# A change to a kernel

A Trainium2 kernel in Tile for eight cores. Each change is traced through the code before it is run; then its result is given, and at the end why.

## The inputs

From the reference program:

~~~python
kernel_name = 'mk_seq_preln_d1_jaxref_r4_292138'
_drawn_inputs = setup_float32
def setup_float32(seed: int=0):
    np.random.seed(seed)
    _w = jnp.asarray
    def _L0_attn_setup():
        import jax, jax.numpy as jnp
        import numpy as np
        DIM = 256
        N_HEADS = 16
        HEAD_DIM = DIM // N_HEADS
        D_LATENT = 64
        B, T = (1, 1024)
        key = jax.random.key(0)
        ks = jax.random.split(key, 6)
        s = 0.02
        return {'x': jax.random.normal(ks[0], (B, T, DIM), dtype=jnp.float32), 'W_DKV': jax.random.normal(ks[1], (DIM, D_LATENT), dtype=jnp.float32) * s, 'W_UK': jax.random.normal(ks[2], (D_LATENT, DIM), dtype=jnp.float32) * s, 'W_UV': jax.random.normal(ks[3], (D_LATENT, DIM), dtype=jnp.float32) * s, 'W_UQ': jax.random.normal(ks[4], (DIM, DIM), dtype=jnp.float32) * s, 'W_O': jax.random.normal(ks[5], (DIM, DIM), dtype=jnp.float32) * s}
    _L0_attn_in = _L0_attn_setup()
    def _L0_ffn_setup():
        import jax, jax.numpy as jnp
        import numpy as np
        D_MODEL = 256
        D_FF = 512
        NUM_EXPERTS = 8
        TOP_K = 2
        BATCH, SEQ = (2, 512)
        key = jax.random.key(0)
        ks = jax.random.split(key, 5)
        s = 0.02
        x = jax.random.normal(ks[0], (BATCH, SEQ, D_MODEL), jnp.float32)
        Wr = jax.random.normal(ks[1], (D_MODEL, NUM_EXPERTS), jnp.float32) * s
        temp = jnp.ones((1,), jnp.float32)
        W1 = jax.random.normal(ks[2], (NUM_EXPERTS, D_MODEL, 2 * D_FF), jnp.float32) * s
        b1 = jnp.zeros((NUM_EXPERTS, 2 * D_FF), jnp.float32)
        W2 = jax.random.normal(ks[3], (NUM_EXPERTS, D_FF, D_MODEL), jnp.float32) * s
        b2 = jnp.zeros((NUM_EXPERTS, D_MODEL), jnp.float32)
        return {'x': x, 'Wr': Wr, 'temp': temp, 'W1': W1, 'b1': b1, 'W2': W2, 'b2': b2}
    _L0_ffn_in = _L0_ffn_setup()
    _d = {'L0_attn_x': _L0_attn_in['x'], 'L0_attn_W_DKV': _L0_attn_in['W_DKV'], 'L0_attn_W_UK': _L0_attn_in['W_UK'], 'L0_attn_W_UV': _L0_attn_in['W_UV'], 'L0_attn_W_UQ': _L0_attn_in['W_UQ'], 'L0_attn_W_O': _L0_attn_in['W_O'], 'L0_ffn_Wr': _L0_ffn_in['Wr'], 'L0_ffn_temp': _L0_ffn_in['temp'], 'L0_ffn_W1': _L0_ffn_in['W1'], 'L0_ffn_b1': _L0_ffn_in['b1'], 'L0_ffn_W2': _L0_ffn_in['W2'], 'L0_ffn_b2': _L0_ffn_in['b2']}
    _x0 = _d['L0_attn_x']
    _d['L0_attn_x'] = jax.random.normal(jax.random.fold_in(jax.random.key(0), 1), (4, 1024, 256), dtype=_x0.dtype)
    del _x0
    return _d
def setup_float32(seed=0):
    import zlib
    import numpy as np
    out = dict(_drawn_inputs(seed))
    spreads = {'L0_ffn_b1': (0.0, 0.8), 'L0_ffn_b2': (0.0, 0.8)}
    factors = {'L0_attn_W_DKV': 8.0,
     'L0_attn_W_UK': 8.0,
     'L0_attn_W_UV': 8.0,
     'L0_attn_W_UQ': 8.0,
     'L0_attn_W_O': 8.0,
     'L0_ffn_W1': 3.029,
     'L0_ffn_W2': 3.007}
    for name, (base, spread) in spreads.items():
        noise = np.random.default_rng([zlib.crc32(name.encode()), seed]).standard_normal(out[name].shape)
        drawn = base * np.exp(spread * noise) if base else spread * noise
        out[name] = jnp.asarray(drawn.astype(out[name].dtype))
    for name, factor in factors.items():
        out[name] = (out[name] * factor).astype(out[name].dtype)
    return out
def setup_inputs():
    return {k: jnp.asarray(v).astype(jnp.bfloat16) for k, v in setup_float32(0).items()}
~~~

## The kernel

This version passes the check below.

~~~python
import numpy as np
import ml_dtypes
import concourse.bass as bass
from concourse import mybir
BF = mybir.dt.bfloat16
F32 = mybir.dt.float32
F16 = mybir.dt.float16
ACTF = mybir.ActivationFunctionType
ALU = mybir.AluOpType
AX = mybir.AxisListType
PSUM = bass.MemoryType.PSUM
ALL = [list(range(8))]
C = 112
NE = 8
SHIFT = 20.0
BIG = 1.0
def input_shard_spec():
    return {"L0_attn_x": (("core_a", "core_b"), None, None)}
def _constants():
    bf = ml_dtypes.bfloat16
    ident = np.eye(128)
    tri = np.triu(np.ones((128, 128)), 1)
    ones = np.ones((128, 128))
    iota = np.broadcast_to(np.arange(C)[None, :, None], (128, C, NE)).reshape(128, C * NE)
    sel = (np.arange(128)[:, None, None] == np.arange(4)[None, :, None]) * np.ones((1, 1, C))
    packed = np.concatenate([ident, tri, ones, iota, sel.reshape(128, 4 * C)], axis=1).astype(bf)
    k = np.arange(128)[None, :, None]
    q = 2 * np.arange(64)[None, None, :] + np.arange(2)[:, None, None]
    keep = (k <= q)
    return packed, ident.astype(np.float16), np.concatenate([keep, keep], axis=2).astype(bf)
def kernel(tc, ins, outs):
    nc = tc.nc
    x = ins["L0_attn_x"]
    out = outs[0]
    packed_np, ident_np, mask_np = _constants()
    packed_d = nc.inline_tensor(packed_np, name="packed_consts")
    ident_d = nc.inline_tensor(ident_np, name="ident_consts")
    mask_d = nc.inline_tensor(mask_np, name="causal_masks")
    ET = mybir.EngineType
    with (
        tc.tile_pool(name="const", bufs=1) as cp,
        tc.tile_pool(name="big", bufs=1) as bp,
        tc.tile_pool(name="work", bufs=2) as wp,
        tc.tile_pool(name="prob", bufs=6) as pp,
        tc.tile_pool(name="s_ps", bufs=1, space=PSUM) as sps,
        tc.tile_pool(name="c_ps", bufs=1, space=PSUM) as cps,
        tc.tile_pool(name="m_ps", bufs=3, space=PSUM) as mps,
        tc.manual_schedule(engines={ET.PE, ET.Activation, ET.DVE, ET.Pool, ET.SP}),
    ):
        x_all = bp.tile([128, 8, 256], BF, name="x_all")
        xo = bp.tile([128, 4, 256], BF, name="xo")
        xv = x[0].rearrange("(t p) d -> p t d", p=128)
        nc.sync.dma_start(out=x_all[:, 0:2, :], in_=xv[:, 0:2, :])
        ident16 = cp.tile([128, 128], F16, name="ident16")
        nc.scalar.dma_start(out=ident16[:], in_=ident_d[:, :])
        nc.sync.dma_start(out=x_all[:, 2:4, :], in_=xv[:, 2:4, :])
        wdkv = cp.tile([128, 2, 64], BF, name="wdkv")
        nc.scalar.dma_start(out=wdkv[:], in_=ins["L0_attn_W_DKV"].rearrange("(c p) n -> p c n", p=128))
        wuq = cp.tile([128, 2, 256], BF, name="wuq")
        nc.sync.dma_start(out=wuq[:], in_=ins["L0_attn_W_UQ"].rearrange("(c p) n -> p c n", p=128))
        wuk = cp.tile([64, 256], BF, name="wuk")
        nc.sync.dma_start(out=wuk[:], in_=ins["L0_attn_W_UK"][:, :])
        wuv = cp.tile([64, 256], BF, name="wuv")
        nc.sync.dma_start(out=wuv[:], in_=ins["L0_attn_W_UV"][:, :])
        nc.sync.dma_start(out=x_all[:, 4:8, :], in_=xv[:, 4:8, :])
        half = nc.sync.partition_id() % 2
        half_pe = nc.tensor.partition_id() % 2
        mask = cp.tile([128, 128], BF, name="mask")
        nc.sync.dma_start(out=mask[:], in_=mask_d[bass.ds(half, 1), :, :])
        consts = cp.tile([128, packed_np.shape[1]], BF, name="consts")
        nc.sync.dma_start(out=consts[:], in_=packed_d[:, :])
        ident = consts[:, 0:128]
        tri = consts[:, 128:256]
        ones = consts[:, 256:384]
        iota = consts[:, 384:384 + C * NE].rearrange("p (c e) -> p c e", e=NE)
        sel = consts[:, 384 + C * NE:384 + C * NE + 4 * C].rearrange("p (a c) -> p a c", c=C)
        xv2 = x[0].rearrange("(T p h) d -> h p T d", p=128, h=2)
        nc.sync.dma_start(out=xo[:], in_=xv2[bass.ds(half, 1), :, :, :])
        wo = cp.tile([128, 2, 256], BF, name="wo")
        wo_src = ins["L0_attn_W_O"].rearrange("(t r a d) n -> t a r d n", t=2, a=2, d=16)
        for t in range(2):
            for a in range(2):
                nc.sync.dma_start(out=wo[64 * a:64 * a + 64, t, :], in_=wo_src[t, a])
        wr = cp.tile([128, 2, 8], BF, name="wr")
        nc.sync.dma_start(out=wr[:], in_=ins["L0_ffn_Wr"].rearrange("(c p) n -> p c n", p=128))
        temp = cp.tile([128, 1], BF, name="temp")
        nc.sync.dma_start(out=temp[:], in_=ins["L0_ffn_temp"][None, :].to_broadcast([128, 1]))
        w1 = bp.tile([128, NE, 2, 1024], BF, name="w1")
        w2 = bp.tile([128, NE, 4, 256], BF, name="w2")
        b1p = cp.tile([128, 2, NE, 128], BF, name="b1p")
        b1r = cp.tile([64, 128], BF, name="b1r")
        b2p = cp.tile([128, 256], BF, name="b2p")
        wuq_p = cp.tile([128, 2, 16, 32], BF, name="wuq_p")
        nc.vector.memset(wuq_p[:, 0, :, 16:32], 0.0)
        nc.vector.memset(wuq_p[:, 1, :, 0:16], 0.0)
        v_aug = bp.tile([128, 8, 16, 32], BF, name="v_aug")
        zeros = cp.tile([128, 512], BF, name="zeros")
        nc.vector.memset(zeros[:], 0.0)
        eps = cp.tile([128, 1], F32, name="eps")
        nc.vector.memset(eps[:], 1e-5)
        nc.gpsimd.memset(v_aug[:, 0:4, :, 16:32], 1.0)
        nc.gpsimd.memset(b1p[:], 0.0)
        nc.gpsimd.memset(b2p[:], 0.0)
        nc.gpsimd.memset(v_aug[:, 4:8, :, 16:32], 1.0)
        for s in range(2):
            nc.sync.dma_start(out=b1p[0:4, s], in_=ins["L0_ffn_b1"].rearrange("e (s c f) -> s c e f", s=2, c=4)[s])
        nc.sync.dma_start(out=b1r[:], in_=ins["L0_ffn_b1"].rearrange("e (k f) -> (e k) f", f=128))
        nc.sync.dma_start(out=b2p[0:8, :], in_=ins["L0_ffn_b2"][:, :])
        for e in range(NE):
            nc.sync.dma_start(out=w1[:, e], in_=ins["L0_ffn_W1"][e].rearrange("(c p) n -> p c n", p=128))
            nc.sync.dma_start(out=w2[:, e], in_=ins["L0_ffn_W2"][e].rearrange("(c p) n -> p c n", p=128))
        mhalf = cp.tile([128, 8], F32, name="mhalf")
        nc.gpsimd.memset(mhalf[:], -0.5)
        wpad = [cp.tile([128, 2, 128], BF, name=f"wpad{gr}") for gr in range(2)]
        for gr in range(2):
            nc.gpsimd.memset(wpad[gr][:], 0.0)
        iota8 = cp.tile([128, NE], F32, name="iota8")
        nc.gpsimd.iota(iota8[:], pattern=[[1, NE]], base=0, channel_multiplier=0,
                       allow_small_or_imprecise_dtypes=True)
        tinv = cp.tile([128, 1], F32, name="tinv")
        xn = bp.tile([128, 8, 256], F16, name="xn")
        xnT = bp.tile([128, 2, 1024], F16, name="xnT")
        cT = bp.tile([64, 1024], F16, name="cT")
        kT = [bp.tile([128, 1024], F16, name=f"kT{t}") for t in range(2)]
        qT = [bp.tile([128, 512], F16, name=f"qT{g}") for g in range(4)]
        dummy = cp.tile([128, 1], F32, name="dummy")
        def split_evac(o, ps, n):
            nc.vector.tensor_copy(o[:, 0:n // 2], ps[:, 0:n // 2])
            nc.scalar.copy(o[:, n // 2:n], ps[:, n // 2:n])
        mvs = [wp.tile([128, 4, 2], F32, name=f"mvs{h}") for h in range(2)]
        rs0 = wp.tile([128, 4], F32, name="rs0")
        ve0 = wp.tile([128, 4], F32, name="ve0")
        rs1 = wp.tile([128, 4], F32, name="rs1")
        ve1 = wp.tile([128, 4], F32, name="ve1")
        def stats(hf, i):
            st6 = wp.tile([128, 6], F32, name="st6")
            nc.vector.bn_stats(st6[:], x_all[:, 4 * hf + i, :])
            nc.vector.bn_aggr(mvs[hf][:, i, :], st6[:])
        def norm(hf, i, rs):
            nc.vector.tensor_scalar(xn[:, 4 * hf + i, :], x_all[:, 4 * hf + i, :], mvs[hf][:, i, 0:1], rs[:, i:i + 1],
                                    op0=ALU.subtract, op1=ALU.mult)
        def q_proj(hf, g):
            t, a = g // 2, g % 2
            own = xnT[:, :, 512 * hf:512 * hf + 512].rearrange("p c (i h) -> p c h i", h=2)
            ps = mps.tile([128, 256], F32, name="m")
            for dc in range(2):
                nc.tensor.matmul(ps[:], wuq_p[:, a, 8 * dc + 4 * t:8 * dc + 4 * t + 4, :],
                                 own[:, dc, bass.ds(half_pe, 1), :], start=dc == 0, stop=dc == 1)
            return qT[g][:, 256 * hf:256 * hf + 256], ps
        def k_proj(hf, t, n=0):
            ps = mps.tile([128, 512], F32, name="m")
            warm(ps, n)
            nc.tensor.matmul(ps[:], wuk[:, 128 * t:128 * t + 128], cT[:, 512 * hf:512 * hf + 512], start=True, stop=True)
            return kT[t][:, 512 * hf:512 * hf + 512], ps
        def v_proj(hf, i, ev=nc.vector.tensor_copy):
            ps = mps.tile([128, 512], F32, name="m")
            for j in range(2):
                t = 4 * hf + i + j
                nc.tensor.matmul(ps[:, 256 * j:256 * j + 256], cT[:, 128 * t:128 * t + 128], wuv[:],
                                 start=True, stop=True)
            ev(v_aug[:, 4 * hf + i:4 * hf + i + 2, :, 0:16], ps[:].rearrange("p (t h d) -> p t h d", t=2, d=16))
        def warm(ps, n):
            for _ in range(n):
                nc.tensor.matmul(ps[:], zeros[:, 0:ps.shape[0]], zeros[:], start=True, stop=True)
        def front0():
            for i in range(4):
                stats(0, i)
                if i % 2:
                    nc.scalar.activation(ve0[:, i - 1:i + 1], mvs[0][:, i - 1:i + 1, 1], ACTF.Sqrt, bias=eps[:, 0:1])
            nc.scalar.activation(dummy[:], eps[:], ACTF.Exp)
            for a in range(2):
                nc.scalar.copy(wuq_p[:, a, :, 16 * a:16 * a + 16],
                               wuq[:].rearrange("p c (j a d) -> p (c j) a d", a=2, d=16)[:, :, a, :])
            tps = [mps.tile([128, 512], F16, name="m") for _ in range(2)]
            pc = mps.tile([64, 512], F32, name="m")
            warm(pc, 12)
            for i in range(4):
                if i % 2 == 0:
                    nc.vector.reciprocal(rs0[:, i:i + 2], ve0[:, i:i + 2])
                norm(0, i, rs0)
                for dc in range(2):
                    nc.tensor.transpose(tps[dc][:, 128 * i:128 * i + 128], xn[:, i, 128 * dc:128 * dc + 128], ident16[:])
            warm(pc, 2)
            stats(1, 0)
            for dc in range(2):
                split_evac(xnT[:, dc, 0:512], tps[dc][:], 512)
            for dc in range(2):
                nc.tensor.matmul(pc[:], wdkv[:, dc, :], xnT[:, dc, 0:512], start=dc == 0, stop=dc == 1)
            stats(1, 1)
            stats(1, 2)
            split_evac(cT[:, 0:512], pc, 512)
            o, pq = q_proj(0, 0)
            nc.scalar.copy(o, pq[:])
            o, pk = k_proj(0, 0, 2)
            split_evac(o, pk, 512)
            o, pq = q_proj(0, 1)
            stats(1, 3)
            nc.scalar.copy(o, pq[:])
            nc.gpsimd.tensor_scalar(ve1[:], mvs[1][:, :, 1], 1e-5, None, op0=ALU.add)
            nc.gpsimd.tensor_tensor(rs1[:], ve1[:], mhalf[:, 0:4], op=ALU.pow)
            v_proj(0, 0)
        def front1():
            act_copy, dve_copy = nc.scalar.copy, nc.vector.tensor_copy
            v_proj(0, 2, act_copy)
            yield 512, False
            o, ps = k_proj(0, 1)
            dve_copy(o, ps[:])
            yield 512, False
            o, ps = q_proj(0, 2)
            act_copy(o, ps[:])
            yield 512, False
            o, ps = q_proj(0, 3)
            act_copy(o, ps[:])
            nc.vector.reciprocal(tinv[:], temp[:])
            for i in range(4):
                norm(1, i, rs1)
            yield 512, True
            tps = [mps.tile([128, 512], F16, name="m") for _ in range(2)]
            for dc in range(2):
                for i in range(4):
                    nc.tensor.transpose(tps[dc][:, 128 * i:128 * i + 128], xn[:, 4 + i, 128 * dc:128 * dc + 128],
                                        ident16[:])
                (dve_copy, act_copy)[dc](xnT[:, dc, 512:1024], tps[dc][:])
            yield 1024, True
            ps = mps.tile([64, 512], F32, name="m")
            for dc in range(2):
                nc.tensor.matmul(ps[:], wdkv[:, dc, :], xnT[:, dc, 512:1024], start=dc == 0, stop=dc == 1)
            split_evac(cT[:, 512:1024], ps, 512)
            yield 1024, True
            o, ps = q_proj(1, 0)
            act_copy(o, ps[:])
            o, ps = k_proj(1, 0)
            dve_copy(o, ps[:])
            yield 1024, False
            o, ps = q_proj(1, 1)
            act_copy(o, ps[:])
            v_proj(1, 0)
            yield 1024, False
            v_proj(1, 2, act_copy)
            o, ps = k_proj(1, 1)
            dve_copy(o, ps[:])
            yield 1024, False
            o, ps = q_proj(1, 2)
            act_copy(o, ps[:])
            o, ps = q_proj(1, 3)
            dve_copy(o, ps[:])
            yield 1024, False
        ctxT = [bp.tile([128, 4, 256], BF, name=f"ctxT{gr}") for gr in range(2)]
        CHUNKS = [
            [[(3, 64), (1, 192), (0, 256)], [(2, 128)]],
            [[(0, 256), (1, 256)], [(2, 256), (3, 256)], [(7, 64), (5, 192), (4, 256)], [(6, 128)]],
        ]
        units = [(gr, g, u) for gr in range(2) for g in range(4) for u in range(len(CHUNKS[gr]))]
        cx = cps.tile([128, 2, 256], F32, name="cx")
        pts = {}
        def scores(n):
            gr, g, u = units[n]
            t = g // 2
            off = 0
            sp = sps.tile([128, 4, 512], F32, name="s", offset=0)
            for kb, w in CHUNKS[gr][u]:
                for r in range(4):
                    nc.tensor.matmul(sp[:, r, off:off + w],
                                     kT[t][32 * r:32 * r + 32, 128 * kb:128 * kb + 128],
                                     qT[g][32 * r:32 * r + 32, 256 * gr + 256 - w:256 * gr + 256],
                                     start=True, stop=True)
                off += w
            for pair in range(2):
                pt = pp.tile([128, 2, 512], BF, name="pt")
                nc.scalar.activation(pt[:, :, 0:off], sp[:, 2 * pair:2 * pair + 2, 0:off], ACTF.Exp, bias=-SHIFT, scale=0.25)
                pts[n, pair] = pt
        def causal(n, pair):
            gr, g, u = units[n]
            pt = pts[n, pair]
            spans = []
            off = 0
            for kb, w in CHUNKS[gr][u]:
                if kb >= 4 * gr:
                    if spans and spans[-1][1] == off:
                        spans[-1][1] = off + 64
                    else:
                        spans.append([off, off + 64])
                off += w
            for lo, hi in spans:
                (nc.gpsimd if gr == 0 and hi - lo == 64 else nc.vector).tensor_tensor(pt[:, :, lo:hi], pt[:, :, lo:hi],
                                        mask[:, None, 0:hi - lo].to_broadcast([128, 2, hi - lo]), op=ALU.mult)
        def values(n):
            gr, g, u = units[n]
            pt = [pts.pop((n, pair)) for pair in range(2)]
            t, a = g // 2, g % 2
            last = len(CHUNKS[gr]) - 1
            offs = {}
            off = 0
            for kb, w in CHUNKS[gr][u]:
                offs[kb] = off
                off += w
            for kb, w in sorted(CHUNKS[gr][u]):
                for r in range(4):
                    nc.tensor.matmul(cx[32 * r:32 * r + 32, g % 2, 256 - w:256],
                                     v_aug[:, kb, 8 * t + 2 * r + a, :], pt[r // 2][:, r % 2, offs[kb]:offs[kb] + w],
                                     start=kb == 0, stop=True, skip_group_check=True)
            if u == last:
                nc.vector.tensor_copy(ctxT[gr][:, g, :], cx[:, g % 2, :])
        x1 = [bp.tile([128, 2, 256], F32, name=f"x1_{gr}") for gr in range(2)]
        xn2 = [bp.tile([128, 2, 256], F16, name=f"xn2_{gr}") for gr in range(2)]
        G = [bp.tile([128, 2, C, NE], BF, name=f"G{gr}") for gr in range(2)]
        GW = [bp.tile([128, 2, C, NE], BF, name=f"GW{gr}") for gr in range(2)]
        def post(gr):
            tp = mps.tile([128, 2, 4, 128], BF, name="m")
            for tt in range(2):
                for g in range(4):
                    nc.tensor.transpose(tp[:, tt, g, :], ctxT[gr][:, g, 128 * tt:128 * tt + 128], ident)
            tpv = tp[:].rearrange("p t g (r w) -> p (t g r) w", w=32)
            rl = wp.tile([128, 32, 1], F32, name="rl")
            nc.vector.reciprocal(rl[:], tpv[:, :, 16:17])
            cn = wp.tile([128, 2, 256], F16, name="cn")
            nc.vector.tensor_tensor(cn[:].rearrange("p t (h d) -> p (t h) d", d=16), tpv[:, :, 0:16],
                                    rl[:].to_broadcast([128, 32, 16]), op=ALU.mult)
            yield 300, True
            tp2 = mps.tile([128, 2, 2, 128], F16, name="m")
            for tt in range(2):
                for dc in range(2):
                    nc.tensor.transpose(tp2[:, tt, dc, :], cn[:, tt, 128 * dc:128 * dc + 128], ident16[:])
            cnT = wp.tile([128, 2, 2, 128], F16, name="cnT")
            (nc.scalar.copy if gr else nc.vector.tensor_copy)(cnT[:], tp2[:])
            yield 300, True
            ps = mps.tile([128, 2, 256], F32, name="m")
            for tt in range(2):
                for dc in range(2):
                    nc.tensor.matmul(ps[:, tt, :], cnT[:, tt, dc, :], wo[:, dc, :], start=dc == 0, stop=dc == 1)
            mv = wp.tile([128, 2, 2], F32, name="mvb")
            for tt in range(2):
                nc.vector.tensor_tensor(x1[gr][:, tt, :], ps[:, tt, :], xo[:, 2 * gr + tt, :], op=ALU.add)
                st6 = wp.tile([128, 6], F32, name="st6b")
                nc.vector.bn_stats(st6[:], x1[gr][:, tt, :])
                nc.vector.bn_aggr(mv[:, tt, :], st6[:])
            rs = wp.tile([128, 2], F32, name="rsb")
            ve = wp.tile([128, 2], F32, name="veb")
            nc.vector.tensor_scalar(ve[:], mv[:, :, 1], 1e-5, None, op0=ALU.add)
            nc.gpsimd.tensor_tensor(rs[:], ve[:], mhalf[:, 0:2], op=ALU.pow)
            yield 300, True
            yield 300, True
            for tt in range(2):
                nc.vector.tensor_scalar(xn2[gr][:, tt, :], x1[gr][:, tt, :], mv[:, tt, 0:1], rs[:, tt:tt + 1],
                                        op0=ALU.subtract, op1=ALU.mult)
            yield 300, True
            tp3 = mps.tile([128, 2, 2, 128], F16, name="m")
            for tt in range(2):
                for dc in range(2):
                    nc.tensor.transpose(tp3[:, tt, dc, :], xn2[gr][:, tt, 128 * dc:128 * dc + 128], ident16[:])
            x2T = wp.tile([128, 2, 2, 128], F16, name="x2T")
            (nc.scalar.copy if gr else nc.vector.tensor_copy)(x2T[:], tp3[:])
            yield 300, True
            lg = mps.tile([128, 2, NE], F32, name="m")
            for tt in range(2):
                for dc in range(2):
                    nc.tensor.matmul(lg[:, tt, :], x2T[:, tt, dc, :], wr[:, dc, :], start=dc == 0, stop=dc == 1)
            lgs = wp.tile([128, 2, NE], F32, name="lgs")
            nc.vector.tensor_scalar(lgs[:], lg[:], tinv[:, 0:1], None, op0=ALU.mult)
            mx = wp.tile([128, 2, 8], F32, name="mx")
            ix = wp.tile([128, 2, 8], mybir.dt.uint32, name="ix")
            for tt in range(2):
                nc.vector.max(mx[:, tt, :], lgs[:, tt, :])
            d = wp.tile([128, 2], F32, name="d")
            nc.vector.tensor_tensor(d[:], mx[:, :, 1], mx[:, :, 0], op=ALU.subtract)
            th = wp.tile([128, 2], F32, name="thd")
            nc.scalar.activation(th[:], d[:], ACTF.Tanh, scale=0.5)
            for tt in range(2):
                nc.vector.max_index(ix[:, tt, :], mx[:, tt, :], lgs[:, tt, :])
            ixf = wp.tile([128, 2, 2], F32, name="ixf")
            nc.vector.tensor_copy(ixf[:], ix[:, :, 0:2])
            e12 = [wp.tile([128, 2, NE], F32, name=f"e{j}") for j in range(2)]
            for j in range(2):
                nc.vector.tensor_tensor(e12[j][:], iota8[:, None, :].to_broadcast([128, 2, NE]),
                                        ixf[:, :, j:j + 1].to_broadcast([128, 2, NE]), op=ALU.is_equal)
            E = wp.tile([128, 2, NE], BF, name="E")
            nc.vector.tensor_tensor(E[:], e12[0][:], e12[1][:], op=ALU.add)
            yield 300, True
            yield 300, True
            pos = mps.tile([128, 2, NE], F32, name="m")
            nc.tensor.matmul(pos[:, 0, :], tri, E[:, 0, :], start=True, stop=True)
            nc.tensor.matmul(pos[:, 1, :], ones, E[:, 0, :], start=True, stop=False)
            nc.tensor.matmul(pos[:, 1, :], tri, E[:, 1, :], start=False, stop=True)
            p12 = wp.tile([128, 2, 2], F32, name="p12")
            nc.vector.tensor_scalar(p12[:, :, 0], th[:], -0.5, 0.5, op0=ALU.mult, op1=ALU.add)
            nc.vector.tensor_scalar(p12[:, :, 1], th[:], 0.5, 0.5, op0=ALU.mult, op1=ALU.add)
            for j in range(2):
                nc.vector.tensor_tensor(e12[j][:], e12[j][:], p12[:, :, j:j + 1].to_broadcast([128, 2, NE]), op=ALU.mult)
            wf = wpad[gr][:, :, 0:NE]
            nc.vector.tensor_tensor(wf, e12[0][:], e12[1][:], op=ALU.add)
            pe = wp.tile([128, 2, NE], F32, name="pe")
            nc.vector.scalar_tensor_tensor(pe[:], pos[:], 1.0, E[:], op0=ALU.add, op1=ALU.mult)
            peb = wp.tile([128, 2, NE], BF, name="peb")
            nc.vector.tensor_scalar(peb[:], pe[:], -1.0, None, op0=ALU.add)
            for tt in range(2):
                nc.vector.tensor_tensor(G[gr][:, tt], iota, peb[:, tt, None, :].to_broadcast([128, C, NE]), op=ALU.is_equal)
            for tt in range(2):
                    nc.gpsimd.tensor_tensor(GW[gr][:, tt], G[gr][:, tt], wf[:, tt, None, :].to_broadcast([128, C, NE]), op=ALU.mult)
            yield 300, True
        fin = bp.tile([128, 4, 256], BF, name="fin")
        b1T = cp.tile([128, 64], F32, name="b1T")
        def moe(gr):
            def ev(i, o, p):
                if gr == 1 and i % 2:
                    nc.scalar.copy(o, p)
                else:
                    nc.vector.tensor_copy(o, p)
            xt = wp.tile([128, 2, NE, C], F16, name="xt")
            for eh in range(2):
                for dc in range(2):
                    ps = mps.tile([128, 4, C], F32, name="m")
                    for tt in range(2):
                        nc.tensor.matmul(ps[:], xn2[gr][:, tt, 128 * dc:128 * dc + 128],
                                         G[gr][:, tt, :, 4 * eh:4 * eh + 4].rearrange("p c e -> p e c"),
                                         start=tt == 0, stop=tt == 1)
                    ev(dc, xt[:, dc, 4 * eh:4 * eh + 4, :], ps[:])
                    yield 900, False
            gt = wp.tile([128, NE + 1, 256], BF, name="gt")
            y_all = wp.tile([128, NE, 256], BF, name="y_all")
            act = {}
            def gates(e0):
                ps = mps.tile([128, 4, 256], BF, name="m")
                for e in range(4):
                    for tt in range(2):
                        nc.tensor.transpose(ps[0:C, e, 128 * tt:128 * tt + 128], GW[gr][:, tt, :, e0 + e], ident)
                nc.vector.tensor_copy(gt[0:C, e0:e0 + 4, :], ps[0:C])
            def gates_b2():
                ps = mps.tile([128, 256], BF, name="m")
                for tt in range(2):
                    nc.tensor.transpose(ps[:, 128 * tt:128 * tt + 128], wpad[gr][:, tt, :], ident)
                nc.vector.tensor_copy(gt[:, NE, :], ps[:])
            def ffn1(e, s, out, bias):
                if bias:
                    nc.tensor.matmul(out, b1p[:, s, e, :], sel, start=True, stop=True, skip_group_check=True)
                for k in range(4):
                    f0 = 512 * s + 128 * k
                    for dc in range(2):
                        nc.tensor.matmul(out[:, k, :], w1[:, e, dc, f0:f0 + 128], xt[:, dc, e, :],
                                         start=not bias and dc == 0, stop=True, skip_group_check=True)
            def ffn2(e):
                yp = mps.tile([128, 256], F32, name="m")
                for c in range(4):
                    nc.tensor.matmul(yp[0:C], act[e][:, c, :], w2[:, e, c, :], start=c == 0, stop=c == 3)
                if late:
                    nc.scalar.copy(y_all[0:C, e], yp[0:C])
                else:
                    nc.vector.tensor_copy(y_all[0:C, e], yp[0:C])
            def scatter(acc, e):
                for tt in range(2):
                    nc.tensor.matmul(acc[tt][:], gt[0:C, e, 128 * tt:128 * tt + 128], y_all[0:C, e],
                                     start=e == 0 and tt == 0, stop=True, skip_group_check=True)
            if gr == 0:
                for e in range(NE):
                    gp = mps.tile([128, 4, C], F32, name="m")
                    ffn1(e, 1, gp[:], True)
                    th = wp.tile([128, 4, C], F32, name="th")
                    nc.scalar.activation(th[:], gp[:], ACTF.Tanh, scale=0.5)
                    if e > 0:
                        yield 1344, False
                        ffn2(e - 1)
                    yield 1024 if e else 1344, False
                    ap = mps.tile([128, 4, C], F32, name="m")
                    ffn1(e, 0, ap[:], True)
                    u = wp.tile([128, 4, C], F32, name="u")
                    nc.vector.scalar_tensor_tensor(u[:], th[:], 1.0, gp[:], op0=ALU.add, op1=ALU.mult)
                    act[e] = wp.tile([128, 4, C], BF, name="act")
                    nc.vector.scalar_tensor_tensor(act[e][:], u[:], 0.5, ap[:], op0=ALU.mult, op1=ALU.mult)
                    if e in (2, 4):
                        yield 1344, False
                        gates(2 * e - 4)
                    if e == 6:
                        yield 1344, False
                        gates_b2()
                    yield 1024, False
                ffn2(NE - 1)
                yield 1024, True
                acc2 = mps.tile([128, 2, 256], F32, name="m")
                acc = [acc2[:, tt, :] for tt in range(2)]
                for e in range(NE):
                    scatter(acc, e)
                    if e in (2, 5):
                        yield 1536, False
            else:
                def first(e):
                    hp = sps.tile([128, 2, 512], F32, name=f"hp{e % 2}", offset=4096 * (e % 2))[:, :, 0:4 * C].rearrange("p s (k c) -> p s k c", c=C)
                    sl = wp.tile([128, 4, C], F32, name="sl")
                    act[e] = wp.tile([128, 4, C], BF, name="actb", bufs=4)
                    for s in (0, 1):
                        ffn1(e, s, hp[:, s], False)
                        if s == 1:
                            for k in range(4):
                                nc.scalar.activation(sl[:, k, :], hp[:, 1, k, :], ACTF.Silu,
                                                     bias=b1T[:, 8 * e + 4 + k:8 * e + 5 + k])
                    for k in range(4):
                        nc.vector.scalar_tensor_tensor(act[e][:, k, :], hp[:, 0, k, :], b1T[:, 8 * e + k:8 * e + k + 1],
                                                       sl[:, k, :], op0=ALU.add, op1=ALU.mult)
                acc = [cx[:, j, :] for j in range(2)]
                for e in range(NE + 3):
                    if e < NE:
                        first(e)
                    if e == 1:
                        gates(0)
                    if 2 <= e < NE + 2:
                        ffn2(e - 2)
                    if e == 2:
                        gates(4)
                        gates_b2()
                    if e >= 3:
                        scatter(acc, e - 3)
            for tt in range(2):
                nc.tensor.matmul(acc[tt][:], gt[:, NE, 128 * tt:128 * tt + 128], b2p[:],
                                 start=False, stop=True, skip_group_check=True)
            for tt in range(2):
                nc.vector.tensor_tensor(fin[:, 2 * gr + tt, :], acc[tt][:], x1[gr][:, tt, :], op=ALU.add)
            yield 512, False
        outv = out.rearrange("b (T p h) d -> T p b (h d)", p=128, h=2)
        def send(gr):
            every = bp.tile([128, 2, 8, 256], BF, name=f"every{gr}")
            with tc.collective(replica_groups=ALL, shared_outs=[every[:]], sems=1) as cc:
                (recv,) = cc.sems
                cc.remote_dma_broadcast_einops(every[:], fin[:, 2 * gr:2 * gr + 2, :], remote_sem=recv,
                                               repeat="R p t d -> S p t R d")
                cc.wait_inc(recv, 16, acquire=[every[:]])
            for tt in range(2):
                nc.sync.dma_start(
                    out=outv[2 * gr + tt], in_=every[:, tt].rearrange("p (b h) d -> p b (h d)", h=2))
        def fill(k):
            for _ in range(k):
                nc.tensor.matmul(cx[:], zeros[:, 0:128], zeros[:], start=False, stop=True, skip_group_check=True)
        def background():
            yield from front1()
            while not ready:
                yield 0, True
            yield from post(0)
            yield from moe(0)
        def slot(budget):
            used = 0
            while used < budget:
                cols, stop = next(bg, (0, True))
                used += cols
                if stop:
                    break
            fill((budget - used) // 512)
        ready = []
        late = []
        light = []
        bg = background()
        front0()
        N = len(units)
        nc.tensor.matmul(cx[:], zeros[:, 0:128], zeros[:], start=True, stop=True, skip_group_check=True)
        scores(0)
        fill(2)
        for n in range(N):
            gr, g, u = units[n]
            if n > 0:
                values(n - 1)
            big = len(CHUNKS[gr][u]) > 1
            causal(n, 0)
            slot(700 if big else 350)
            causal(n, 1)
            if big:
                slot(700)
            if n + 1 < N:
                scores(n + 1)
            if n == 8:
                ready.append(1)
        values(N - 1)
        late.append(1)
        nc.scalar.activation(dummy[:], eps[:], ACTF.Silu)
        ps = mps.tile([128, 64], BF, name="m")
        nc.tensor.transpose(ps[:], b1r[:], ident[0:64, 0:64])
        nc.vector.tensor_copy(b1T[:], ps[:])
        p1 = post(1)
        for _ in p1:
            next(bg, None)
        for _ in bg:
            pass
        send(0)
        for _ in moe(1):
            pass
        send(1)
~~~

## The check

Each version is built for the chip and then run in the instruction-level simulator with its race detector on. The run must end, and the outputs must be finite and agree with the reference within bounds. A version can fail by a data race, a semaphore race, a deadlock, NaN or inf, wrong values, a read of memory that it has not written, or a refusal by the build. The simulator fills memory that was never written with NaN and refuses most reads of bytes that still belong to an earlier tile. Tile gives a tile its slot at its first write; tiles of one tag take their slots in the order in which the code first writes them, while other ready work may be reordered; a deadlock over slots is found when the kernel is built.

## Change 1, to the kernel above

~~~diff
--- before.py
+++ after.py
@@ -13,7 +13,8 @@
 C = 112
 NE = 8
 SHIFT = 20.0
-BIG = 1.0
+L_MIN, L_MAX = 2.0 ** -60, 2.0 ** 100
+GOOD = 128 * 2 * (32 + 2 * NE)
 def input_shard_spec():
     return {"L0_attn_x": (("core_a", "core_b"), None, None)}
 def _constants():
@@ -27,15 +28,17 @@
     k = np.arange(128)[None, :, None]
     q = 2 * np.arange(64)[None, None, :] + np.arange(2)[:, None, None]
     keep = (k <= q)
-    return packed, ident.astype(np.float16), np.concatenate([keep, keep], axis=2).astype(bf)
+    qpos = 2 * (128 * np.arange(4)[None, None, :] + np.arange(128)[None, :, None]) + np.arange(2)[:, None, None]
+    return packed, ident.astype(np.float16), np.concatenate([keep, keep], axis=2).astype(bf), qpos.astype(np.float32)
 def kernel(tc, ins, outs):
     nc = tc.nc
     x = ins["L0_attn_x"]
     out = outs[0]
-    packed_np, ident_np, mask_np = _constants()
+    packed_np, ident_np, mask_np, qpos_np = _constants()
     packed_d = nc.inline_tensor(packed_np, name="packed_consts")
     ident_d = nc.inline_tensor(ident_np, name="ident_consts")
     mask_d = nc.inline_tensor(mask_np, name="causal_masks")
+    qpos_d = nc.inline_tensor(qpos_np, name="query_positions")
     ET = mybir.EngineType
     with (
         tc.tile_pool(name="const", bufs=1) as cp,
@@ -109,6 +112,10 @@
         for e in range(NE):
             nc.sync.dma_start(out=w1[:, e], in_=ins["L0_ffn_W1"][e].rearrange("(c p) n -> p c n", p=128))
             nc.sync.dma_start(out=w2[:, e], in_=ins["L0_ffn_W2"][e].rearrange("(c p) n -> p c n", p=128))
+        qpos = cp.tile([128, 4], F32, name="qpos")
+        nc.sync.dma_start(out=qpos[:], in_=qpos_d[bass.ds(half, 1), :, :])
+        kpos = cp.tile([128, 1024], F32, name="kpos")
+        good = cp.tile([128, 4], BF, name="good")
         mhalf = cp.tile([128, 8], F32, name="mhalf")
         nc.gpsimd.memset(mhalf[:], -0.5)
         wpad = [cp.tile([128, 2, 128], BF, name=f"wpad{gr}") for gr in range(2)]
@@ -316,6 +323,11 @@
             cn = wp.tile([128, 2, 256], F16, name="cn")
             nc.vector.tensor_tensor(cn[:].rearrange("p t (h d) -> p (t h) d", d=16), tpv[:, :, 0:16],
                                     rl[:].to_broadcast([128, 32, 16]), op=ALU.mult)
+            lo = wp.tile([128, 32, 1], F32, name="lo")
+            nc.vector.tensor_scalar(lo[:], tpv[:, :, 16:17], L_MIN, None, op0=ALU.is_ge)
+            hi = wp.tile([128, 32, 1], F32, name="hi")
+            nc.vector.scalar_tensor_tensor(hi[:], tpv[:, :, 16:17], L_MAX, lo[:], op0=ALU.is_le, op1=ALU.mult,
+                                           accum_out=good[:, 2 * gr:2 * gr + 1])
             yield 300, True
             tp2 = mps.tile([128, 2, 2, 128], F16, name="m")
             for tt in range(2):
@@ -394,6 +406,9 @@
             nc.vector.tensor_scalar(peb[:], pe[:], -1.0, None, op0=ALU.add)
             for tt in range(2):
                 nc.vector.tensor_tensor(G[gr][:, tt], iota, peb[:, tt, None, :].to_broadcast([128, C, NE]), op=ALU.is_equal)
+            fits = wp.tile([128, 2, NE], F32, name="fits")
+            nc.vector.scalar_tensor_tensor(fits[:], pe[:], float(C), ones[:, 0:2 * NE].rearrange("p (t e) -> p t e", e=NE),
+                                           op0=ALU.is_le, op1=ALU.mult, accum_out=good[:, 2 * gr + 1:2 * gr + 2])
             for tt in range(2):
                     nc.gpsimd.tensor_tensor(GW[gr][:, tt], G[gr][:, tt], wf[:, tt, None, :].to_broadcast([128, C, NE]), op=ALU.mult)
             yield 300, True
@@ -513,6 +528,128 @@
             for tt in range(2):
                 nc.vector.tensor_tensor(fin[:, 2 * gr + tt, :], acc[tt][:], x1[gr][:, tt, :], op=ALU.add)
             yield 512, False
+        total = cp.tile([1, 1], mybir.dt.int32, name="total")
+        def count():
+            ps = mps.tile([1, 4], F32, name="m")
+            nc.tensor.matmul(ps[:], ones[:, 0:1], good[:], start=True, stop=True)
+            tf = wp.tile([1, 1], F32, name="tf")
+            nc.vector.tensor_reduce(tf[:], ps[:], axis=AX.X, op=ALU.add)
+            nc.vector.tensor_copy(total[:], tf[:])
+        def recompute():
+            x2T = bp.tile([128, 2, 512], F16, name="fb_x2T")
+            wts = bp.tile([128, 4, NE], F32, name="fb_wts")
+            for T in range(4):
+                gr, tt = T // 2, T % 2
+                nk = 256 * (T + 1)
+                pen = bp.tile([128, 1024], F32, name="fb_pen")
+                nc.vector.tensor_scalar(pen[:, 0:nk], kpos[:, 0:nk], qpos[:, T:T + 1], -1e30, op0=ALU.is_gt, op1=ALU.mult)
+                cn = bp.tile([128, 256], F16, name="fb_cn")
+                for g in range(4):
+                    for r in range(4):
+                        head = 8 * (g // 2) + 2 * r + g % 2
+                        sp = sps.tile([128, 1024], F32, name=f"fb_s{r % 2}", offset=4096 * (r % 2))
+                        for j in range(0, nk, 512):
+                            w = min(512, nk - j)
+                            nc.tensor.matmul(sp[:, j:j + w], qT[g][32 * r:32 * r + 32, 128 * T:128 * T + 128],
+                                             kT[g // 2][32 * r:32 * r + 32, j:j + w], start=True, stop=True)
+                        sc = bp.tile([128, 1024], F32, name="fb_sc")
+                        nc.vector.scalar_tensor_tensor(sc[:, 0:nk], sp[:, 0:nk], 0.25, pen[:, 0:nk], op0=ALU.mult, op1=ALU.add)
+                        nm = wp.tile([128, 1], F32, name="fb_nm")
+                        nc.vector.reduce_max(nm[:], sc[:, 0:nk], axis=AX.X, negate=True)
+                        pr = bp.tile([128, 1024], BF, name="fb_pr")
+                        nc.scalar.activation(pr[:, 0:nk], sc[:, 0:nk], ACTF.Exp, bias=nm[:])
+                        tp = mps.tile([128, 8, 128], BF, name="m")
+                        for kb in range(nk // 128):
+                            nc.tensor.transpose(tp[:, kb, :], pr[:, 128 * kb:128 * kb + 128], ident)
+                        pT = bp.tile([128, 8, 128], BF, name="fb_pT")
+                        nc.vector.tensor_copy(pT[:, 0:nk // 128], tp[:, 0:nk // 128])
+                        o = mps.tile([128, 32], F32, name="m")
+                        for kb in range(nk // 128):
+                            nc.tensor.matmul(o[:], pT[:, kb, :], v_aug[:, kb, head, :], start=kb == 0, stop=kb == nk // 128 - 1)
+                        li = wp.tile([128, 1], F32, name="fb_li")
+                        nc.vector.reciprocal(li[:], o[:, 16:17])
+                        nc.vector.tensor_scalar(cn[:, 64 * g + 16 * r:64 * g + 16 * r + 16], o[:, 0:16], li[:], None, op0=ALU.mult)
+                xr = x1[gr][:, tt, :]
+                def flip(dst, src):
+                    tq = mps.tile([128, 2, 128], F16, name="m")
+                    for dc in range(2):
+                        nc.tensor.transpose(tq[:, dc, :], src[:, 128 * dc:128 * dc + 128], ident16[:])
+                    nc.vector.tensor_copy(dst, tq[:])
+                cnT = bp.tile([128, 2, 128], F16, name="fb_cnT")
+                flip(cnT[:], cn)
+                ps = mps.tile([128, 256], F32, name="m")
+                for dc in range(2):
+                    nc.tensor.matmul(ps[:], cnT[:, dc, :], wo[:, dc, :], start=dc == 0, stop=dc == 1)
+                nc.vector.tensor_tensor(xr, ps[:], xo[:, T, :], op=ALU.add)
+                st6 = wp.tile([128, 6], F32, name="fb_st6")
+                nc.vector.bn_stats(st6[:], xr)
+                mv = wp.tile([128, 2], F32, name="fb_mv")
+                nc.vector.bn_aggr(mv[:], st6[:])
+                rs = wp.tile([128, 1], F32, name="fb_rs")
+                nc.vector.tensor_scalar(rs[:], mv[:, 1:2], 1e-5, -0.5, op0=ALU.add, op1=ALU.pow)
+                xs = bp.tile([128, 256], F16, name="fb_xs")
+                nc.vector.tensor_scalar(xs[:], xr, mv[:, 0:1], rs[:], op0=ALU.subtract, op1=ALU.mult)
+                flip(x2T[:, :, 128 * T:128 * T + 128], xs)
+                lg = mps.tile([128, NE], F32, name="m")
+                for dc in range(2):
+                    nc.tensor.matmul(lg[:], x2T[:, dc, 128 * T:128 * T + 128], wr[:, dc, :], start=dc == 0, stop=dc == 1)
+                lgs = wp.tile([128, NE], F32, name="fb_lgs")
+                nc.vector.tensor_scalar(lgs[:], lg[:], tinv[:, 0:1], None, op0=ALU.mult)
+                mx = wp.tile([128, 8], F32, name="fb_mx")
+                nc.vector.max(mx[:], lgs[:])
+                ix = wp.tile([128, 8], mybir.dt.uint32, name="fb_ix")
+                nc.vector.max_index(ix[:], mx[:], lgs[:])
+                ixf = wp.tile([128, 2], F32, name="fb_ixf")
+                nc.vector.tensor_copy(ixf[:], ix[:, 0:2])
+                d = wp.tile([128, 1], F32, name="fb_d")
+                nc.vector.tensor_tensor(d[:], mx[:, 1:2], mx[:, 0:1], op=ALU.subtract)
+                th = wp.tile([128, 1], F32, name="fb_th")
+                nc.scalar.activation(th[:], d[:], ACTF.Tanh, scale=0.5)
+                for j in range(2):
+                    pj = wp.tile([128, 1], F32, name="fb_pj")
+                    nc.vector.tensor_scalar(pj[:], th[:], 0.5 if j else -0.5, 0.5, op0=ALU.mult, op1=ALU.add)
+                    ej = wp.tile([128, NE], F32, name=f"fb_e{j}")
+                    nc.vector.tensor_scalar(ej[:], iota8[:], ixf[:, j:j + 1], pj[:], op0=ALU.is_equal, op1=ALU.mult)
+                    if j == 0:
+                        nc.vector.tensor_copy(wts[:, T, :], ej[:])
+                    else:
+                        nc.vector.tensor_tensor(wts[:, T, :], wts[:, T, :], ej[:], op=ALU.add)
+                nc.vector.tensor_copy(wpad[gr][:, tt, 0:NE], wts[:, T, :])
+                tw = mps.tile([128, 128], BF, name="m")
+                nc.tensor.transpose(tw[:], wpad[gr][:, tt, :], ident)
+                wT = wp.tile([128, 128], BF, name="fb_wT")
+                nc.vector.tensor_copy(wT[:], tw[:])
+                pb = mps.tile([128, 256], F32, name="m")
+                nc.tensor.matmul(pb[:], wT[:], b2p[:], start=True, stop=True)
+                nc.vector.tensor_tensor(xr, xr, pb[:], op=ALU.add)
+            for e in range(NE):
+                act = bp.tile([128, 4, 512], BF, name="fb_act")
+                for k in range(4):
+                    hs = []
+                    for s in (1, 0):
+                        h = mps.tile([128, 512], F32, name="m")
+                        f0 = 512 * s + 128 * k
+                        for dc in range(2):
+                            nc.tensor.matmul(h[:], w1[:, e, dc, f0:f0 + 128], x2T[:, dc, :], start=dc == 0, stop=dc == 1)
+                        hs.append(h)
+                    gs = bp.tile([128, 512], F32, name="fb_gs")
+                    nc.vector.tensor_scalar(gs[:], hs[0][:], b1T[:, 8 * e + 4 + k:8 * e + 5 + k], None, op0=ALU.add)
+                    th = bp.tile([128, 512], F32, name="fb_tg")
+                    nc.scalar.activation(th[:], gs[:], ACTF.Tanh, scale=0.5)
+                    nc.vector.tensor_scalar(th[:], th[:], 0.5, 0.5, op0=ALU.mult, op1=ALU.add)
+                    nc.vector.tensor_tensor(gs[:], gs[:], th[:], op=ALU.mult)
+                    nc.vector.scalar_tensor_tensor(act[:, k, :], hs[1][:], b1T[:, 8 * e + k:8 * e + k + 1], gs[:],
+                                                   op0=ALU.add, op1=ALU.mult)
+                for T in range(4):
+                    yp = mps.tile([128, 256], F32, name="m")
+                    for k in range(4):
+                        nc.tensor.matmul(yp[:], act[:, k, 128 * T:128 * T + 128], w2[:, e, k, :], start=k == 0, stop=k == 3)
+                    xr = x1[T // 2][:, T % 2, :]
+                    nc.vector.scalar_tensor_tensor(xr, yp[:], wts[:, T, e:e + 1], xr, op0=ALU.mult, op1=ALU.add)
+            nc.vector.tensor_copy(fin[:, 0:2, :], x1[0][:])
+            for z in (xn2[1], G[1], GW[1], wpad[1]):
+                nc.vector.memset(z[:], 0.0)
+            nc.scalar.activation(dummy[:], eps[:], ACTF.Silu)
         outv = out.rearrange("b (T p h) d -> T p b (h d)", p=128, h=2)
         def send(gr):
             every = bp.tile([128, 2, 8, 256], BF, name=f"every{gr}")
@@ -564,6 +701,8 @@
                 scores(n + 1)
             if n == 8:
                 ready.append(1)
+                nc.gpsimd.iota(kpos[:], pattern=[[1, 1024]], base=0, channel_multiplier=0,
+                               allow_small_or_imprecise_dtypes=True)
         values(N - 1)
         late.append(1)
         nc.scalar.activation(dummy[:], eps[:], ACTF.Silu)
@@ -573,8 +712,12 @@
         p1 = post(1)
         for _ in p1:
             next(bg, None)
+        count()
         for _ in bg:
             pass
+        passed = nc.values_load(total[0:1, 0:1], engines=[ET.PE, ET.Activation, ET.DVE], min_val=0, max_val=GOOD)
+        with tc.If(passed < GOOD):
+            recompute()
         send(0)
         for _ in moe(1):
             pass
~~~

### Trace

1. Hunks in the diff's order.
- Constants: `BIG` goes; `L_MIN`, `L_MAX` and `GOOD = 128 * 2 * (32 + 2 * NE)` arrive. `_constants` gains `qpos` of [2,128,4] fp32, bound to `qpos_d`.
- `cp` gains `qpos` [128,4] F32 (sync DMA), `kpos` [128,1024] F32 and `good` [128,4] BF; later `total` [1,1] int32.
- `post`: `lo`, `hi` and `fits` in `wp`, with two `accum_out=` into columns of `good`.
- `count()`: one `m` bank, `tf`, `total`.
- `recompute()`: many `fb_*` tags in `bp` and `wp`, `fb_s0`/`fb_s1` in `sps` at offsets 0 and 4096, and `m` banks.
- Main loop: a Pool `iota` into `kpos` at n == 8. Tail: `count()`, `values_load`, `tc.If(passed < GOOD)`.

2. Is `GOOD` consistent? Each half gives 32 denominator flags per partition and 2*8 = 16 `fits` flags. Two halves give 96 per partition, and 96*128 = 12288 = 128*2*48. `pe` is (position+1)*E, so unselected entries are 0 and pass `<= 112`. The sums 32 and 16 are exact in bf16. The count closes for data in which no expert overflows 112 rows and every denominator lies within `L_MIN` and `L_MAX`.

3. Who writes `good` before `count()` reads all four columns? `post(0)` writes 0 and 1, `post(1)` writes 2 and 3. `p1` is exhausted before `count()`. `post(0)` lies in `bg`: front1 and post(0) are drawn by slots from n == 8 onwards, and `for _ in p1: next(bg, None)` advances further. units 0..7 are gr 0, and 8..23 are gr 1, so the draws after `ready` are many. Closed by that order.

4. Operand legality of the two flags. `hi` reads `tpv` from PSUM and `lo` from SBUF, so only one tensor input is in PSUM, as required on VectorE. `fits` takes `pe` and `ones`, both SBUF from partition 0, so there is no quadrant conflict. The accumulator output, though, is `good`, declared `BF`: an accumulation along the free dimension with a 2-byte destination. The sums are exact, but a builder guard against low-precision accumulation looks at dtype, not value. The Trainium skill does not say whether this form is guarded; this remains a possible build refusal.

5. `qpos` and `kpos`. `qpos_d[bass.ds(half, 1), :, :]` is 128x4 fp32, the same form as the mask load. `kpos` is written by the Pool iota at n == 8 and first read in `recompute`, after it. Values to 1023 are exact in fp32. Closed.

6. PSUM in `recompute`. The `s` tile covers 4 banks, `cx` one and `m` three: 8 banks. `fb_s0` is 1024*4 = 4096 bytes at offset 0 and `fb_s1` another 4096 at 4096, inside the four banks of `s`. Each matmul writes w <= 512 fp32, one bank. `hs` holds two `m` slots of three at once. `tp` is 8*128*2 = 2048 bytes, one bank. No slot cycle shows: `tp` is copied to `pT` before `o` is needed. Closed.

7. Does `recompute` use engines outside the `If` engine list? Its calls are `nc.tensor`, `nc.vector` and `nc.scalar` only, matching `engines=[ET.PE, ET.Activation, ET.DVE]`. Closed on engines.

8. Does the SBUF still fit? The pools are all open together, and a tag owns `bufs` slots of its largest tile. The sum per partition follows, with small tiles rounded to 32 bytes.
- `cp` before: ident16 256, wdkv 256, wuq 1024, wuk 512, wuv 512, mask 256, consts 1728*2 = 3456, wo 1024, wr 32, temp 32, b1p 4096, b1r 256, b2p 512, wuq_p 2048, zeros 1024, eps/mhalf/iota8/tinv/dummy 160, wpad 1024, b1T 256: 16736. Added: kpos 4096, qpos, good and total 96. After: 20928.
- `bp` before: x_all 4096, xo 2048, w1 32768, w2 16384, v_aug 8192, xn 4096, xnT 4096, cT 2048, kT 4096, qT 4096, ctxT 4096, x1 4096, xn2 2048, G 7168, GW 7168, fin 2048, every 2*8192 = 16384: 124928.
- `bp` added: fb_x2T 2048, fb_wts 128, fb_pen 4096, fb_cn 512, fb_sc 4096, fb_pr 2048, fb_pT 2048, fb_cnT 512, fb_xs 512, fb_act 4096, fb_gs 2048, fb_tg 2048: 24192. After: 149120.

9. The remaining pools.
- `wp` before, one slot each: the front's seven small tags 224; the post tags 3904 (cn, cnT and x2T 1024 each, rl 128, the rest small); xt 3584, gt 4608, y_all 4096, th 1792, u 1792, act 896, sl 1792: 22688. Two buffers make 45376, and `actb` with bufs=4 adds 3584: 48960.
- `wp` added: lo and hi 256, fits 64, tf 32, fourteen small `fb_` tags 448, fb_wT 256: 1056, doubled 2112. After: 51072.
- `pp`: 2048*6 = 12288.
- Before: 16736 + 124928 + 48960 + 12288 = 202912 bytes, which is 198.2 KiB. After: 20928 + 149120 + 51072 + 12288 = 233408 bytes, 227.9 KiB.

10. Against the limit: the Trainium skill's SBUF page gives 224 KiB active per partition on trn2 and about 208 KiB (212992 bytes) usable after the DMA-descriptor scratch. The old total agrees with that by 10080 bytes; the new one exceeds it by 20416, and exceeds even 229376 by 4032.

11. Could the new tiles reuse space of dead ones? `x_all` and `xn` are finished by then, but the new tiles carry their own names, such as `fb_sc`, in the same open pools. Where reuse of another tag's bytes is wanted, as for `hp` over `s`, the code writes `offset=` explicitly; no `fb_` SBUF tile has one. Does the untaken `If` spare the space? No: slots are assigned at build, whichever way the branch goes at run time.

12. Weighing. The counting logic, PSUM reuse and engine set hold up. The SBUF demand of 233408 bytes against about 212992 is met at build on every schedule, before any simulated instruction; the bf16 `accum_out` is a second, less certain ground of the same kind. The forecast is a build refusal for lack of SBUF space.

Verdict before the run: the build refuses it (chance of passing: 10 in 100).

### Result

The version was refused by the build.

~~~text
ValueError: Not enough space for pool "work" with 49.875 kb per partition, max_allocated=0 in MemoryType.SB. There was 41.78125 kb per partition left
Pool allocated at kernel.py:56
~~~

## Trying a fix

Steps 8 to 10 found this. The message puts pool "work" at 49.875 kb against 41.78125 kb left, so 8288 bytes are missing, and `prob` still needs 12288. A repair must free 20576; bytes whose tiles are dead before `recompute` cost nothing.

~~~diff
--- before.py
+++ after.py
@@ -537,10 +537,10 @@
             nc.vector.tensor_copy(total[:], tf[:])
         def recompute():
-            x2T = bp.tile([128, 2, 512], F16, name="fb_x2T")
+            x2T = bp.tile([128, 2, 512], F16, name="cT")
             wts = bp.tile([128, 4, NE], F32, name="fb_wts")
             for T in range(4):
                 gr, tt = T // 2, T % 2
                 nk = 256 * (T + 1)
-                pen = bp.tile([128, 1024], F32, name="fb_pen")
+                pen = bp.tile([128, 1024], F32, name="x_all")
                 nc.vector.tensor_scalar(pen[:, 0:nk], kpos[:, 0:nk], qpos[:, T:T + 1], -1e30, op0=ALU.is_gt, op1=ALU.mult)
                 cn = bp.tile([128, 256], F16, name="fb_cn")
@@ -553,14 +553,14 @@
                             nc.tensor.matmul(sp[:, j:j + w], qT[g][32 * r:32 * r + 32, 128 * T:128 * T + 128],
                                              kT[g // 2][32 * r:32 * r + 32, j:j + w], start=True, stop=True)
-                        sc = bp.tile([128, 1024], F32, name="fb_sc")
+                        sc = bp.tile([128, 1024], F32, name="xn")
                         nc.vector.scalar_tensor_tensor(sc[:, 0:nk], sp[:, 0:nk], 0.25, pen[:, 0:nk], op0=ALU.mult, op1=ALU.add)
                         nm = wp.tile([128, 1], F32, name="fb_nm")
                         nc.vector.reduce_max(nm[:], sc[:, 0:nk], axis=AX.X, negate=True)
-                        pr = bp.tile([128, 1024], BF, name="fb_pr")
+                        pr = bp.tile([128, 1024], BF, name="ctxT0")
                         nc.scalar.activation(pr[:, 0:nk], sc[:, 0:nk], ACTF.Exp, bias=nm[:])
                         tp = mps.tile([128, 8, 128], BF, name="m")
                         for kb in range(nk // 128):
                             nc.tensor.transpose(tp[:, kb, :], pr[:, 128 * kb:128 * kb + 128], ident)
-                        pT = bp.tile([128, 8, 128], BF, name="fb_pT")
+                        pT = bp.tile([128, 8, 128], BF, name="ctxT1")
                         nc.vector.tensor_copy(pT[:, 0:nk // 128], tp[:, 0:nk // 128])
                         o = mps.tile([128, 32], F32, name="m")
@@ -624,5 +624,5 @@
                 nc.vector.tensor_tensor(xr, xr, pb[:], op=ALU.add)
             for e in range(NE):
-                act = bp.tile([128, 4, 512], BF, name="fb_act")
+                act = bp.tile([128, 4, 512], BF, name="xnT")
                 for k in range(4):
                     hs = []
@@ -633,7 +633,7 @@
                             nc.tensor.matmul(h[:], w1[:, e, dc, f0:f0 + 128], x2T[:, dc, :], start=dc == 0, stop=dc == 1)
                         hs.append(h)
-                    gs = bp.tile([128, 512], F32, name="fb_gs")
+                    gs = bp.tile([128, 512], F32, name="G0")
                     nc.vector.tensor_scalar(gs[:], hs[0][:], b1T[:, 8 * e + 4 + k:8 * e + 5 + k], None, op0=ALU.add)
-                    th = bp.tile([128, 512], F32, name="fb_tg")
+                    th = bp.tile([128, 512], F32, name="GW0")
                     nc.scalar.activation(th[:], gs[:], ACTF.Tanh, scale=0.5)
                     nc.vector.tensor_scalar(th[:], th[:], 0.5, 0.5, op0=ALU.mult, op1=ALU.add)
~~~

Eight scratch tiles share slots with tiles last read before the `If`, each at least as large. That removes 22528 bytes against the missing 20576, leaving 1952. No renamed tag is used after `recompute`, so no slot cycle should arise. The new risk is a slot handed over inside the branch. The bf16 `accum_out`, `values_load` and `tc.If` may hold a fault that the space error hid. A pass is more likely than not. Chance of passing: 66 in 100.

The patched version stopped with an error in the simulator.

~~~text
concourse.bass_interp.WorkerFailure: Worker process crashed during simulation: 3 (exit code 1)
Worker 3 raised NotImplementedError: DVE TensorScalarPtr wait:S[DVE_88]>=267 out=[dt.float32@fb_rs_1809_set:[[1, 128], [1, 1]]] in=[dt.float32@fb_mv_1807_set+1:[[2, 128], [1, 1]], 0.00001, -0.5] op0=AluOpType.add reverse0=False op1=AluOpType.pow reverse1=False apply_transpose=False is_tensor_scalar_addr=False is_scalar_tensor_tensor=False is_tensor_tensor_scan=False negate_second_output=False  update:S[DVE_88]++1 layer=timed_kernel: pow has no VectorE implementation on trn2 (neuron-cc rejects it); use GpSimd
~~~

### A second try, on top of the first

The first fault is gone: the version builds and simulates, and another fault that it hid now shows. Worker 3 reached `fb_rs`, so its branch ran; the message does not tell which flag brought its count below `GOOD`. The operands `fb_mv+1`, 0.00001 and -0.5 are those of `nc.vector.tensor_scalar(rs[:], mv[:, 1:2], 1e-5, -0.5, op0=ALU.add, op1=ALU.pow)`, a line change 1 added. VectorE has no `pow`, as the message says, and both older uses of `ALU.pow` run on `nc.gpsimd`. The repair must supply 1/sqrt(variance + 1e-5). Pool would do it, but `values_load` gives the condition to PE, Activation and DVE only. `front0` already has a form within those engines: a `Sqrt` activation with `bias=eps[:, 0:1]`, then a VectorE reciprocal. No other `pow` stands in `recompute`.

~~~diff
--- before.py
+++ after.py
@@ -587,5 +587,6 @@
                 nc.vector.bn_aggr(mv[:], st6[:])
                 rs = wp.tile([128, 1], F32, name="fb_rs")
-                nc.vector.tensor_scalar(rs[:], mv[:, 1:2], 1e-5, -0.5, op0=ALU.add, op1=ALU.pow)
+                nc.scalar.activation(rs[:], mv[:, 1:2], ACTF.Sqrt, bias=eps[:, 0:1])
+                nc.vector.reciprocal(rs[:], rs[:])
                 xs = bp.tile([128, 256], F16, name="fb_xs")
                 nc.vector.tensor_scalar(xs[:], xr, mv[:, 0:1], rs[:], op0=ALU.subtract, op1=ALU.mult)
~~~

`Sqrt` and `reciprocal` both run in `front0`, and `eps` holds 1e-5, so `rs` receives the same value without Pool. The tile and its slot are unchanged, and the SBUF total stays. The rest of `recompute` has not been seen to run: the routing, the experts over `xnT`, `G0` and `GW0`, and the closing memsets. Its layout agrees with the main path, but a race over a handed-on slot or a value outside the bounds remains possible. Chance of passing: 66 in 100.

The patched version passed the check.

The run confirms that the build finds room and that the run ends within the bounds; the patched version was not run on a chip. The patch cures both faults: eight scratch tiles no longer demand bytes of their own, and `rs` no longer needs `pow`. It gives up no part of the change; old contents such as `x_all` are lost once the branch runs. The second try's "the same value" holds only up to rounding: ScalarE evaluates `Sqrt` from a fitted table, so `rs` need not equal the `pow` result bit for bit. Why worker 3 counted below `GOOD` stays open.

## Why change 1 failed

The rule behind the first error comes from the message and the pool declarations: all pools stay open together, slots are reserved at build, and an untaken `If` spares nothing. Before the change the pools' total stayed within the roughly 208 KiB that the Trainium skill's SBUF figure leaves usable.

The second fault is one of engines. By the simulator's message `pow` has no VectorE implementation on trn2, and neuron-cc rejects it. Nothing in the kernel had met that rule before, because its older `pow` calls ran on Pool.

On a chip. The build refuses this version, so no program exists and nothing reaches a chip.

The trace in hindsight. The forecast was right. Steps 8 to 10 decided it, and their totals for `cp` plus `bp` fit the space that the message says was left within 160 bytes of the 208 KiB budget. Step 11 rightly denied implicit reuse under new names; the patched version reuses dead tiles' slots by giving the new tiles their names.

Step 3 is false in one detail: `front1` is drawn by slots from n == 0, and because `ready.append(1)` closes the pass of n == 8, `post(0)` is drawn only from n == 9. Its conclusion that all four columns of `good` are written before `count()` stands.

The second ground, the bf16 `accum_out` of step 4, closes: the patched version keeps those lines and the build accepts them. Step 7 asked only which engines `recompute` calls, not whether each can do its operation, and so passed over the `pow` on `nc.vector`.

The first try's run entered the arm on worker 3, so its count was below `GOOD`. Step 2 closes the count only for data in which no expert overflows 112 rows and every denominator lies within its limits; the runs do not show whether an overflow, a denominator outside its limits or the accumulation itself lowered it. The patched version keeps the counting lines and passed, which supports the arm's values but checks none of them alone.

To carry over. When a change adds a rarely taken branch with its own named tiles to pools already nearly full, total every open pool in bytes per partition against the roughly 208 KiB usable on trn2, because an untaken `If` still reserves its slots. Then check each operation in the branch against its engine, since the branch may be taken.
